# A change to a kernel

A Trainium2 kernel in Tile for eight cores. Each change is traced through the code before it is run; then its result is given, and at the end why.

## The inputs

From the reference program:

~~~python
kernel_name = 'mk_cond_resid_d2_seqx_r4_274de9'
~~~

The reference program's inputs, by name, type and shape, before any split over the cores:

~~~text
x: bfloat16 [4, 512, 512]
cond_2048: bfloat16 [4, 512]
L0_cond_rms_weight: bfloat16 [512]
L0_cond_Wk: bfloat16 [512, 512]
L0_cond_Wo: bfloat16 [512, 512]
L0_cond_ln_gamma: bfloat16 [512]
L0_cond_ln_beta: bfloat16 [512]
L1_cond_ada_w: bfloat16 [512, 3072]
L1_cond_ada_b: bfloat16 [3072]
L1_cond_qkv_w: bfloat16 [512, 6144]
L1_cond_qkv_b: bfloat16 [6144]
L1_cond_out_w: bfloat16 [2048, 512]
L1_cond_out_b: bfloat16 [512]
L1_cond_ffn_w1: bfloat16 [512, 2048]
L1_cond_ffn_b1: bfloat16 [2048]
L1_cond_ffn_w2: bfloat16 [2048, 512]
L1_cond_ffn_b2: bfloat16 [512]
~~~

## The kernel

This version passes the check below.

~~~python
import contextlib
import concourse.bass as bass
import concourse.tile as tile
from concourse import mybir
from concourse.masks import make_identity
from concourse.libnrt import PhysicalAddress, get_dma_mask_from_physical, logical_to_physical_core_id
BF = mybir.dt.bfloat16
F32 = mybir.dt.float32
I32 = mybir.dt.int32
ALU = mybir.AluOpType
ACTF = mybir.ActivationFunctionType
AX = mybir.AxisListType
ET = mybir.EngineType
GROUPS = [list(range(8))]
def input_shard_spec():
    return {"x": (("core_a", "core_b"), None, None)}
def kernel(tc, ins, outs):
    nc = tc.nc
    ins = {k: v[tuple(slice(None) for _ in v.shape)] for k, v in ins.items()}
    x_in = ins["x"]
    cond = ins["cond_2048"]
    out = outs[0]
    xflat = x_in.flatten_outer_dims()
    with (
        tc.sbuf_pool(name="const", bufs=1) as cp,
        tc.sbuf_pool(name="work", bufs=1) as wp,
        tc.psum_pool(name="ps", bufs=1) as pp,
        contextlib.ExitStack() as front,
    ):
        ap = front.enter_context(tc.sbuf_pool(name="ada", bufs=1))
        early = contextlib.ExitStack()
        fp = early.enter_context(tc.sbuf_pool(name="front", bufs=1))
        def psum(tag, shape, dt=F32, bufs=2):
            return pp.tile(shape, dt, name=tag, tag=tag, bufs=bufs)
        coll = contextlib.ExitStack()
        x1T = cp.tile([128, 2, 4, 256], BF, name="x1T")
        send = cp.tile([128, 8, 256], BF, name="send")
        otown = cp.tile([128, 8, 256], BF, name="otown")
        otpeer = cp.tile([128, 8, 256], BF, name="otpeer")
        ev0 = cp.tile([128, 8, 512], BF, name="ev0")
        ev1 = cp.tile([128, 2, 8, 256], BF, name="ev1")
        def swap(dst, src, sem):
            for arm in tc.SwitchCoreId([ET.Pool], n=128):
                me = arm.pa.phys
                pa = PhysicalAddress.from_phys(me ^ 1)
                cc.remote_dma(dst, src, remote_sem=cc.sems[sem], pid=pa.pnc, routing_id=pa.rid,
                              dma_engine_mask=get_dma_mask_from_physical(me, pa.phys))
            cc.wait_inc(cc.sems[sem], 16, acquire=[dst])
        cc = coll.enter_context(tc.collective(replica_groups=GROUPS, shared_outs=[x1T[:], otpeer[:], ev0[:], ev1[:]], sems=8))
        man = contextlib.ExitStack()
        man.enter_context(tc.manual_schedule(engines={ET.PE, ET.DVE, ET.Activation, ET.Pool, ET.SP}))
        ident = cp.tile([128, 128], BF, name="ident")
        ones_f = cp.tile([128, 128], F32, name="ones_f")
        ones_b = cp.tile([1, 128], BF, name="ones_b")
        epsc = cp.tile([128, 1], F32, name="epsc")
        warm = fp.tile([128, 512], BF, name="warm")
        ind = cp.tile([128, 4, 8], BF, name="ind")
        nc.vector.memset(warm[:], 0.0)
        nc.vector.memset(ind[:], 0.0)
        for j in range(4):
            nc.vector.memset(ind[0:64, j, 2 * j : 2 * j + 1], 1.0)
            nc.vector.memset(ind[64:128, j, 2 * j + 1 : 2 * j + 2], 1.0)
        nc.vector.memset(epsc[:], 1e-6)
        nc.vector.memset(ones_f[:], 1.0)
        nc.vector.memset(ones_b[:], 1.0)
        wk_sb = fp.tile([128, 4, 512], BF, name="wk_sb")
        x_all = fp.tile([128, 4, 512], BF, name="x_all")
        wo_sb = fp.tile([128, 4, 512], BF, name="wo_sb")
        x_sb = fp.tile([128, 2, 512], BF, name="x_sb")
        gb = fp.tile([128, 2, 512], BF, name="gb")
        rowsa = cp.tile([36, 128], BF, name="rowsa")
        rowsb = cp.tile([40, 128], BF, name="rowsb")
        biasbc = cp.tile([128, 2, 512], BF, name="biasbc")
        adabrow = cp.tile([1, 2, 512], BF, name="adabrow")
        ada_sb = ap.tile([128, 4, 3072], BF, name="ada_sb")
        qw_sb = cp.tile([128, 4, 3, 1024], BF, name="qw_sb")
        ow_sb = cp.tile([128, 16, 512], BF, name="ow_sb")
        w1_sb = cp.tile([128, 4, 2048], BF, name="w1_sb")
        adav = ins["L1_cond_ada_w"].rearrange("(k p) c -> p k c", p=128)
        qwv = ins["L1_cond_qkv_w"].rearrange("(k p) (s c) -> p k s c", p=128, s=3)
        qkvb = ins["L1_cond_qkv_b"].rearrange("(s a p) -> a s p", s=3, p=128)
        ow = ins["L1_cond_out_w"]
        nc.scalar.dma_start(out=wk_sb[:], in_=ins["L0_cond_Wk"].rearrange("(j p) d -> p j d", p=128))
        nc.scalar.dma_start(out=rowsa[0:4, :], in_=ins["L0_cond_rms_weight"].rearrange("(a p) -> a p", p=128))
        nc.scalar.dma_start(out=rowsa[4:8, :], in_=cond[1, :].rearrange("(a p) -> a p", p=128))
        nc.scalar.dma_start(out=rowsa[12:36, :], in_=ins["L1_cond_ada_b"].rearrange("(a p) -> a p", p=128))
        nc.scalar.preload_act_table_set("natural_log_exp_and_others")
        pid = nc.partition_id(engines=[ET.SP, ET.Pool])
        hh = pid % 2
        bidx = pid // 2
        nc.sync.dma_start(out=x_all[:], in_=xflat.rearrange("(j p) d -> p j d", p=128))
        nc.sync.dma_start(out=rowsa[8:12, :], in_=cond[bass.ds(bidx, 1), :].rearrange("o (a p) -> (o a) p", p=128))
        nc.sync.dma_start(out=wo_sb[:], in_=ins["L0_cond_Wo"].rearrange("(j p) d -> p j d", p=128))
        nc.sync.dma_start(out=x_sb[:], in_=xflat[bass.ds(hh * 256, 256), :].rearrange("(j p) d -> p j d", p=128))
        for j, name in enumerate(("L0_cond_ln_gamma", "L0_cond_ln_beta")):
            nc.sync.dma_start(out=gb[:, j, :], in_=ins[name].unsqueeze(0).to_broadcast([128, 512]))
        nc.sync.dma_start(out=ada_sb[:, :, 0:1024], in_=adav[:, :, 0:1024])
        for s in (2, 0, 1):
            nc.sync.dma_start(out=qw_sb[:, :, s, 0:512], in_=qwv[:, :, s, bass.ds(hh * 1024, 512)])
        make_identity(nc, ident[:])
        for s in range(3):
            nc.gpsimd.dma_start(out=rowsb[8 * s : 8 * s + 8, :], in_=qkvb[bass.ds(hh * 8, 8), s, :])
        nc.gpsimd.dma_start(out=rowsb[24:40, :], in_=ins["L1_cond_ffn_b1"].rearrange("(a p) -> a p", p=128))
        def dummy(n, w=512):
            p = psum("o", [128, 512], bufs=1)
            for _ in range(n):
                nc.tensor.matmul(p[:, 0:w], lhsT=warm[:, 0:128], rhs=warm[:, 0:w], start=True, stop=True)
        wkT = fp.tile([128, 4, 512], BF, name="wkT")
        woT = fp.tile([128, 4, 512], BF, name="woT")
        cols = cp.tile([128, 36], F32, name="cols")
        condc = cp.tile([128, 4], BF, name="condc")
        condbc = cp.tile([128, 4, 128], BF, name="condbc")
        rwq = cp.tile([128, 4], F32, name="rwq")
        blkb = cp.tile([128, 4, 8], BF, name="blkb")
        kst = cp.tile([128, 4, 16], F32, name="kst")
        sm = cp.tile([128, 64], F32, name="sm")
        bw = fp.tile([8, 512], BF, name="bw")
        wl = cp.tile([8, 128], BF, name="wl")
        xb = fp.tile([128, 2, 512], F32, name="xb")
        def wtrans(w_src, w_dst, c):
            pt = psum("tp", [128, 512], BF)
            for j in range(4):
                nc.tensor.transpose(pt[:, j * 128 : (j + 1) * 128], w_src[:, j, c * 128 : (c + 1) * 128], ident[:])
            if c % 2 == 0:
                nc.vector.tensor_copy(w_dst[:, c, :], pt[:])
            else:
                nc.scalar.copy(w_dst[:, c, :], pt[:])
        ksum = fp.tile([128, 16], F32, name="ksum")
        rsx = cp.tile([128, 2], F32, name="rsx")
        bwm = cp.tile([8, 1], F32, name="bwm")
        wlf = fp.tile([8, 128], F32, name="wlf")
        dummy(8)
        for c in range(4):
            wtrans(wk_sb, wkT, c)
        pb = psum("mm", [128, 4, 8])
        for c in range(4):
            for j in range(4):
                nc.tensor.matmul(pb[:, c, :], lhsT=x_all[:, j, c * 128 : (c + 1) * 128], rhs=ind[:, j, :], start=(j == 0), stop=(j == 3))
        nc.vector.tensor_copy(blkb[:], pb[:])
        pc = psum("mm", [128, 36], BF)
        nc.tensor.transpose(pc[:], rowsa[:], ident[0:36, 0:36])
        nc.vector.tensor_copy(cols[:], pc[:])
        nc.vector.tensor_tensor(rwq[:], cols[:, 0:4], cols[:, 4:8], op=ALU.mult)
        dummy(1)
        pk = psum("mm", [128, 4, 8])
        for c in range(4):
            for k in range(4):
                nc.tensor.matmul(pk[:, c, :], lhsT=wkT[:, k, c * 128 : (c + 1) * 128], rhs=blkb[:, k, :], start=(k == 0), stop=(k == 3))
        nc.scalar.activation(kst[:, :, 0:8], pk[:], ACTF.Square)
        nc.vector.tensor_tensor(kst[:, :, 8:16], pk[:], rwq[:].unsqueeze(2).to_broadcast([128, 4, 8]), op=ALU.mult)
        nc.vector.tensor_reduce(ksum[:], kst[:].rearrange("p k n -> p n k"), axis=AX.X, op=ALU.add)
        nc.gpsimd.tensor_copy(condbc[:], cols[:, 8:12].unsqueeze(2).to_broadcast([128, 4, 128]))
        for j in range(2):
            nc.gpsimd.tensor_tensor(xb[:, j, :], x_sb[:, j, :], gb[:, 1, :], op=ALU.add)
        wtrans(wo_sb, woT, 0)
        wtrans(wo_sb, woT, 1)
        dummy(2)
        nc.vector.tensor_reduce(rsx[:, 0:1], x_sb[:, 0, :], axis=AX.X, op=ALU.add)
        ps_ = psum("mm", [128, 16])
        nc.tensor.matmul(ps_[:], lhsT=ones_f[:], rhs=ksum[:], start=True, stop=True)
        nc.scalar.activation(sm[:, 0:8], ps_[:, 0:8], ACTF.Ln, bias=epsc[:], scale=1.0 / 512)
        nc.scalar.activation(sm[:, 32:40], sm[:, 0:8], ACTF.Exp, scale=-0.5)
        wtrans(wo_sb, woT, 2)
        wtrans(wo_sb, woT, 3)
        nc.vector.tensor_tensor(sm[:, 8:16], sm[:, 32:40], ps_[:, 8:16], op=ALU.mult)
        nc.vector.tensor_reduce(sm[:, 16:17], sm[:, 8:16], axis=AX.X, op=ALU.max, negate=True)
        nc.scalar.activation(sm[:, 24:32], sm[:, 8:16], ACTF.Exp, bias=sm[:, 16:17], scale=1.0, accum_out=sm[:, 17:18])
        nc.vector.tensor_reduce(rsx[:, 1:2], x_sb[:, 1, :], axis=AX.X, op=ALU.add)
        nc.vector.tensor_copy(condc[:], cols[:, 8:12])
        nc.vector.reciprocal(sm[:, 18:19], sm[:, 17:18])
        nc.vector.tensor_tensor(sm[0:8, 48:56], sm[0:8, 24:32], ident[0:8, 0:8], op=ALU.mult)
        nc.vector.tensor_reduce(sm[0:8, 19:20], sm[0:8, 48:56], axis=AX.X, op=ALU.add)
        nc.vector.tensor_scalar(wl[:], sm[0:8, 19:20].to_broadcast([8, 128]), sm[0:8, 18:19], None, op0=ALU.mult)
        pbw = psum("mm", [8, 512])
        for k in range(4):
            nc.tensor.matmul(pbw[:], lhsT=blkb[:, k, :], rhs=woT[:, k, :], start=(k == 0), stop=(k == 3))
        nc.scalar.activation(bw[:], pbw[:], ACTF.Identity, accum_out=bwm[:])
        nc.vector.tensor_copy(wlf[:], wl[:])
        px = [psum("s", [128, 512], bufs=3) for j in range(2)]
        pxa = [psum("tp", [128, 512]) for j in range(2)]
        for p in pxa, px:
            for j in range(2):
                nc.tensor.matmul(p[j][:], lhsT=ident[:], rhs=x_sb[:, j, :], start=True, stop=False)
        pm = psum("mm", [128, 1])
        nc.tensor.matmul(pm[:], lhsT=wlf[:], rhs=bwm[:], start=True, stop=True)
        for j in range(2):
            for p in pxa, px:
                nc.tensor.matmul(p[j][:], lhsT=wl[:], rhs=bw[:], start=False, stop=True)
        adac = cp.tile([128, 24], F32, name="adac")
        def ada_cols(c0, n):
            pa = psum("o", [128, 8], bufs=1)
            for c in range(n):
                for k in range(4):
                    nc.tensor.matmul(pa[:, c : c + 1], lhsT=ada_sb[:, k, (c0 + c) * 128 : (c0 + c + 1) * 128], rhs=condc[:, k : k + 1], start=(k == 0), stop=(k == 3))
            nc.vector.tensor_tensor(adac[:, c0 : c0 + n], pa[:, 0:n], cols[:, 12 + c0 : 12 + c0 + n], op=ALU.add)
            nc.vector.tensor_scalar(adac[:, c0 + 4 : c0 + 8], adac[:, c0 + 4 : c0 + 8], 1.0, None, op0=ALU.add)
        x2 = cp.tile([128, 2, 512], F32, name="x2")
        def rstd(dst, tmp, var, scale=1.0):
            nc.scalar.activation(tmp, var, ACTF.Ln, bias=epsc[:], scale=scale)
            nc.scalar.activation(dst, tmp, ACTF.Exp, scale=-0.5)
        def bn(s, src):
            st = wp.tile([128, 6], F32, name="st", tag="st", bufs=4)
            nc.vector.bn_stats(st[:], src)
            nc.vector.bn_aggr(s[:, 0:2], st[:])
        def rsqrt(u, xv, w):
            ui, xi = u.bitcast(I32), xv.bitcast(I32)
            nc.vector.tensor_scalar(ui, xi, 1, None, op0=ALU.logical_shift_right)
            nc.vector.tensor_scalar(ui, ui, -1, 0x5F3759DF, op0=ALU.mult, op1=ALU.add)
            for c in (3.0, 12.0):
                nc.vector.scalar_tensor_tensor(w, u, xv, u, op0=ALU.mult, op1=ALU.mult)
                nc.vector.scalar_tensor_tensor(u, w, c, u, op0=ALU.subtract, op1=ALU.mult)
        def lnstat():
            return wp.tile([128, 8], F32, name="lnst", tag="lnst", bufs=4)
        def ln_norm(s, src):
            xn = wp.tile([128, 512], BF, name="xn", tag="xn", bufs=2)
            nc.vector.tensor_scalar(xn[:], src, s[:, 0:1], s[:, 3:4], op0=ALU.subtract, op1=ALU.mult)
            return xn
        def ln_T(xn, dst, t0, sh, sc):
            for half in range(2):
                pt = psum("tp", [128, 2, 128], BF)
                for c in (0, 1):
                    cc_ = 2 * half + c
                    nc.tensor.transpose(pt[:, c, :], xn[:, cc_ * 128 : (cc_ + 1) * 128], ident[:])
                for c in (0, 1):
                    cc_ = 2 * half + c
                    d = dst[:, cc_, t0 : t0 + 128]
                    if half == 0:
                        nc.vector.tensor_scalar(d, pt[:, c, :], adac[:, sc + cc_ : sc + cc_ + 1], adac[:, sh + cc_ : sh + cc_ + 1], op0=ALU.mult, op1=ALU.add)
                    else:
                        nc.scalar.activation(d, pt[:, c, :], ACTF.Identity, bias=adac[:, sh + cc_ : sh + cc_ + 1], scale=adac[:, sc + cc_ : sc + cc_ + 1])
        nm = cp.tile([128, 16], F32, name="nm")
        nc.vector.tensor_scalar(nm[:, 0:2], rsx[:], pm[:], -1.0 / 512, op0=ALU.add, op1=ALU.mult)
        tt = [wp.tile([128, 512], F32, name="t", tag="t", bufs=2) for j in range(2)]
        sq = fp.tile([128, 512], BF, name="sq")
        for j in range(2):
            nc.scalar.activation(sq[:], pxa[j][:], ACTF.Square, bias=nm[:, j : j + 1], scale=1.0, accum_out=nm[:, 2 + j : 3 + j])
            rstd(nm[:, 6 + j : 7 + j], nm[:, 4 + j : 5 + j], nm[:, 2 + j : 3 + j], 1.0 / 512)
        for j in range(2):
            nc.vector.scalar_tensor_tensor(tt[j][:], px[j][:], nm[:, j : j + 1], gb[:, 0, :], op0=ALU.add, op1=ALU.mult)
        l1 = [lnstat(), lnstat()]
        nc.vector.scalar_tensor_tensor(x2[:, 0, :], tt[0][:], nm[:, 6:7], xb[:, 0, :], op0=ALU.mult, op1=ALU.add, accum_out=nm[:, 8:9])
        nc.vector.scalar_tensor_tensor(x2[:, 1, :], tt[1][:], nm[:, 7:8], xb[:, 1, :], op0=ALU.mult, op1=ALU.add)
        nc.vector.tensor_scalar(l1[0][:, 4:5], nm[:, 8:9], -1.0 / 512, None, op0=ALU.mult)
        nc.vector.tensor_scalar(l1[0][:, 0:1], nm[:, 8:9], 1.0 / 512, None, op0=ALU.mult)
        bn(l1[1], x2[:, 1, :])
        nc.scalar.activation(sq[:], x2[:, 0, :], ACTF.Square, bias=l1[0][:, 4:5], scale=1.0, accum_out=l1[0][:, 5:6])
        rstd(l1[0][:, 3:4], l1[0][:, 2:3], l1[0][:, 5:6], 1.0 / 512)
        rstd(l1[1][:, 3:4], l1[1][:, 2:3], l1[1][:, 1:2])
        ada_cols(0, 8)
        dummy(9)
        xn = [ln_norm(l1[j], x2[:, j, :]) for j in range(2)]
        ln_T(xn[0], x1T[:, 0], 0, 0, 4)
        dummy(2)
        ln_T(xn[1], x1T[:, 0], 128, 0, 4)
        dummy(3)
        pcb = psum("mm", [128, 40], BF)
        nc.tensor.transpose(pcb[:], rowsb[:], ident[0:40, 0:40])
        colsb = cp.tile([128, 40], F32, name="colsb")
        nc.vector.tensor_copy(colsb[:], pcb[:])
        swap(x1T[:, 1], x1T[:, 0], 0)
        for j, name in enumerate(("L1_cond_out_b", "L1_cond_ffn_b2")):
            nc.gpsimd.dma_start(out=biasbc[:, j, :], in_=ins[name].unsqueeze(0).to_broadcast([128, 512]))
        for gi, c0 in ((0, 1024), (1, 2560)):
            nc.gpsimd.dma_start(out=adabrow[:, gi, :], in_=ins["L1_cond_ada_b"][c0 : c0 + 512].unsqueeze(0))
        for s in (2, 0, 1):
            nc.gpsimd.dma_start(out=qw_sb[:, :, s, 512:1024], in_=qwv[:, :, s, bass.ds(hh * 1024 + 512, 512)])
        nc.gpsimd.dma_start(out=ada_sb[:, :, 1024:3072], in_=adav[:, :, 1024:3072])
        nc.gpsimd.dma_start(out=ow_sb[:, 0:8, :], in_=ow[bass.ds(hh * 1024, 1024), :].rearrange("(a p) d -> p a d", p=128))
        nc.gpsimd.dma_start(out=ow_sb[:, 8:16, :], in_=ow[bass.ds((1 - hh) * 1024, 1024), :].rearrange("(a p) d -> p a d", p=128))
        nc.gpsimd.dma_start(out=w1_sb[:], in_=ins["L1_cond_ffn_w1"].rearrange("(k p) c -> p k c", p=128))
        early.close()
        lp = front.enter_context(tc.sbuf_pool(name="late", bufs=1, reuse_waits="tile"))
        w2_sb = lp.tile([128, 16, 512], BF, name="w2_sb")
        nc.gpsimd.dma_start(out=w2_sb[:], in_=ins["L1_cond_ffn_w2"].rearrange("(k p) c -> p k c", p=128))
        man.close()
        gates = cp.tile([128, 2, 512], F32, name="gates")
        def gate_rows(gi):
            c0 = (1024, 2560)[gi]
            pg = psum("s", [128, 512], bufs=3)
            for k in range(4):
                nc.tensor.matmul(pg[:], lhsT=condbc[:, k, :], rhs=ada_sb[:, k, c0 : c0 + 512], start=(k == 0), stop=False)
            nc.tensor.matmul(pg[:], lhsT=ones_b[:], rhs=adabrow[:, gi, :], start=False, stop=True)
            nc.scalar.copy(gates[:, gi, :], pg[:])
        SCALE = 128.0 ** -0.5
        v_sb = cp.tile([128, 2, 4, 512], BF, name="v_sb")
        qT, kT = {}, {}
        def qk_evac(h, s, p):
            t = wp.tile([128, 512], BF, name=f"qk{s}", tag=f"qk{s}", bufs=3)
            b = colsb[:, 8 * s + h : 8 * s + h + 1]
            if s == 0:
                nc.vector.tensor_scalar(t[:], p[:], b, SCALE, op0=ALU.add, op1=ALU.mult)
                qT[h] = t
            else:
                nc.scalar.activation(t[:], p[:], ACTF.Identity, bias=b, scale=1.0)
                kT[h] = t
        def qk(h, s):
            p = psum("mm", [128, 512])
            for k in range(4):
                nc.tensor.matmul(p[:], lhsT=qw_sb[:, k, s, h * 128 : (h + 1) * 128], rhs=x1T[:, :, k, :], start=(k == 0), stop=(k == 3))
            qk_evac(h, s, p)
        def qk_half(h, s, half, p):
            for k in range(4):
                nc.tensor.matmul(p[:, half * 256 : half * 256 + 256], lhsT=qw_sb[:, k, s, h * 128 : (h + 1) * 128], rhs=x1T[:, half, k, :], start=(k == 0), stop=(k == 3))
        def vproj(g, j):
            p = psum("mm", [128, 512])
            for k in range(4):
                lhsT = x1T[:, j // 2, k, (j % 2) * 128 : (j % 2 + 1) * 128]
                nc.tensor.matmul(p[:], lhsT=lhsT, rhs=qw_sb[:, k, 2, g * 512 : (g + 1) * 512], start=(k == 0), stop=(k == 3))
            nc.scalar.copy(v_sb[:, g, j, :], p[:])
        P, ST = {}, {}
        def score(h, i):
            if i == 0:
                ST[h] = wp.tile([128, 12], F32, name="sst", tag="sst", bufs=3)
            s = ST[h]
            p = psum("s", [128, 512], bufs=3)
            nc.tensor.matmul(p[:], lhsT=qT[h][:, i * 128 : (i + 1) * 128], rhs=kT[h][:], start=True, stop=True)
            nc.vector.tensor_reduce(s[:, i : i + 1], p[:], axis=AX.X, op=ALU.max, negate=True)
            pr = wp.tile([128, 512], BF, name="pr", tag="pr", bufs=4)
            nc.scalar.activation(pr[:], p[:], ACTF.Exp, bias=s[:, i : i + 1], scale=1.0, accum_out=s[:, 4 + i : 5 + i])
            nc.vector.reciprocal(s[:, 8 + i : 9 + i], s[:, 4 + i : 5 + i])
            pn = wp.tile([128, 512], BF, name="pn", tag="pn", bufs=8)
            nc.vector.tensor_scalar(pn[:], pr[:], s[:, 8 + i : 9 + i], None, op0=ALU.mult)
            P[h, i] = pn
        PT = {}
        def ptrans(h, j):
            pt = psum("tp", [128, 512], BF)
            for i in range(4):
                nc.tensor.transpose(pt[:, i * 128 : (i + 1) * 128], P[h, i][:, j * 128 : (j + 1) * 128], ident[:])
            ptb = wp.tile([128, 512], BF, name="ptb", tag="ptb", bufs=4)
            if j % 2 == 0:
                nc.vector.tensor_copy(ptb[:], pt[:])
            else:
                nc.scalar.copy(ptb[:], pt[:])
            PT[h, j] = ptb
        PO = {}
        def pv(h, j):
            if j == 0:
                PO[h] = psum("o", [128, 512], bufs=1)
            po = PO[h]
            nc.tensor.matmul(po[:], lhsT=v_sb[:, h // 4, j, (h % 4) * 128 : (h % 4 + 1) * 128], rhs=PT[h, j][:], start=(j == 0), stop=(j == 3))
            if j == 3:
                b = colsb[:, 16 + h : 17 + h]
                nc.vector.tensor_scalar(send[:, h, :], po[:, 256:512], b, None, op0=ALU.add)
                nc.scalar.activation(otown[:, h, :], po[:, 0:256], ACTF.Identity, bias=b, scale=1.0)
        acc = {}
        def oproj(i, heads):
            if i not in acc:
                acc[i] = psum("mm", [128, 512])
            for a in heads:
                s_ = otown if a < 8 else otpeer
                nc.tensor.matmul(acc[i][:], lhsT=s_[:, a % 8, i * 128 : (i + 1) * 128], rhs=ow_sb[:, a, :], start=(a == 0), stop=(a == 15))
        vproj(0, 0)
        vproj(0, 1)
        pq = [psum("mm", [128, 512]) for s in range(2)]
        for half in range(2):
            for s in range(2):
                qk_half(0, s, half, pq[s])
                if half == 1:
                    qk_evac(0, s, pq[s])
        vproj(0, 2)
        score(0, 0)
        score(0, 1)
        vproj(0, 3)
        score(0, 2)
        score(0, 3)
        qk(1, 0)
        qk(1, 1)
        extra = {
            (0, 2): lambda: vproj(1, 0),
            (0, 3): lambda: vproj(1, 1),
            (1, 2): lambda: vproj(1, 2),
            (1, 3): lambda: vproj(1, 3),
            (1, 1): lambda: gate_rows(0),
                        (6, 1): lambda: oproj(0, range(0, 6)),
            (7, 0): lambda: (oproj(0, range(8, 14)), oproj(0, (6,))),
            (7, 2): lambda: oproj(1, range(0, 4)),
            (7, 3): lambda: oproj(1, range(8, 14)),
        }
        x2g = cp.tile([128, 2, 512], F32, name="x2g")
        x2hl = cp.tile([128, 2, 512], BF, name="x2hl")
        def fold_bias(gi, dst):
            gbias = wp.tile([128, 512], F32, name="gbias", tag="gbias", bufs=1)
            nc.gpsimd.tensor_tensor(gbias[:], biasbc[:, gi, :], gates[:, gi, :], op=ALU.mult)
            for i in range(2):
                nc.gpsimd.tensor_tensor(dst[:, i, :], x2[:, i, :], gbias[:], op=ALU.add)
        def fold_gate(heads):
            for a in heads:
                nc.gpsimd.tensor_tensor(ow_sb[:, a, :], ow_sb[:, a, :], gates[:, 0, :], op=ALU.mult)
        for h in range(8):
            if 2 <= h < 6:
                fold_gate(range((h - 2) * 4, (h - 2) * 4 + 4))
            if h == 6:
                fold_bias(0, x2g)
                nc.gpsimd.tensor_copy(x2hl[:, 0, :], x2g[:, 0, :])
                nc.gpsimd.tensor_tensor(x2hl[:, 1, :], x2g[:, 0, :], x2hl[:, 0, :], op=ALU.subtract)
            for i in range(4):
                if h + 1 < 8:
                    score(h + 1, i)
                ptrans(h, i)
                if h + 2 < 8 and i < 2:
                    qk(h + 2, i)
                if (h, i) in extra:
                    extra[h, i]()
                if i >= 1:
                    pv(h, i - 1)
            pv(h, 3)
            if h % 2 == 1:
                swap(otpeer[:, h - 1 : h + 1, :], send[:, h - 1 : h + 1, :], 1 + h // 2)
        for e in range(2):
            nc.tensor.matmul(acc[0][:], lhsT=ident[:], rhs=x2hl[:, e, :], start=False, stop=False)
        oproj(0, (7, 14, 15))
        x3 = lp.tile([128, 2, 512], F32, name="x3")
        x2T = lp.tile([128, 2, 4, 128], BF, name="x2T")
        man.enter_context(tc.manual_schedule(engines={ET.PE, ET.DVE, ET.Activation}))
        ls = [lnstat(), lnstat()]
        bn(ls[0], acc[0][:])
        rstd(ls[0][:, 3:4], ls[0][:, 2:3], ls[0][:, 1:2])
        nc.scalar.preload_act_table(ACTF.Gelu)
        ada_cols(12, 8)
        gate_rows(1)
        xn = ln_norm(ls[0], acc[0][:])
        ln_T(xn, x2T[:, 0], 0, 12, 16)
        nc.scalar.copy(x3[:, 0, :], acc[0][:])
        oproj(1, (4, 5, 6, 7, 14, 15))
        nc.vector.tensor_tensor(x3[:, 1, :], acc[1][:], x2g[:, 1, :], op=ALU.add)
        bn(ls[1], x3[:, 1, :])
        nc.vector.tensor_scalar(ls[1][:, 2:3], ls[1][:, 1:2], 256.0, 256e-6, op0=ALU.mult, op1=ALU.add)
        rsqrt(ls[1][:, 3:4], ls[1][:, 2:3], ls[1][:, 4:5])
        xn1 = ln_norm(ls[1], x3[:, 1, :])
        fold_bias(1, x2)
        for i in range(2):
            nc.gpsimd.tensor_tensor(x3[:, i, :], x3[:, i, :], x2[:, i, :], op=ALU.add)
        hT = lp.tile([128, 2, 16, 128], BF, name="hT")
        fin = lp.tile([128, 2, 512], BF, name="fin")
        ov = out[:, :, :].flatten_outer_dims().rearrange("(r i p) d -> i p r d", r=8, i=2, p=128)
        def gather(i, c0, w, slots, sem):
            for arm in tc.SwitchCoreId([ET.Pool], n=256):
                base = arm.logical - arm.logical % 8
                phys = [logical_to_physical_core_id(base + r, arm.node_id_4, trn_type="TRN2") for r in range(8)]
                me = arm.logical % 8
                if me == 0:
                    total = sum(bin(get_dma_mask_from_physical(phys[r], phys[0])).count("1") for r in range(1, 8))
                    cc.wait_inc(cc.sems[sem], total, acquire=[slots])
                else:
                    pa = PhysicalAddress.from_phys(phys[0], node_id=arm.node_id_4)
                    cc.remote_dma(slots[:, me, :], fin[:, i, c0 : c0 + w], remote_sem=cc.sems[sem], pid=pa.pnc, routing_id=pa.rid,
                                  dma_engine_mask=get_dma_mask_from_physical(phys[me], phys[0]))
            nc.scalar.dma_start(out=ov[i, :, 0, c0 : c0 + w], in_=fin[:, i, c0 : c0 + w])
            with tc.If(pid == 0):
                nc.sync.dma_start(out=ov[i, :, 1:8, c0 : c0 + w], in_=slots[:, 1:8, :])
        for i in range(2):
            for m in range(16):
                p = psum(("s", "s", "s", "tp", "tp")[m % 5], [128, 128], bufs=3 if m % 5 < 3 else 2)
                for k in range(4):
                    nc.tensor.matmul(p[:], lhsT=w1_sb[:, k, m * 128 : (m + 1) * 128], rhs=x2T[:, i, k, :], start=(k == 0), stop=(k == 3))
                nc.scalar.activation(hT[:, i, m, :], p[:], ACTF.Gelu, bias=colsb[:, 24 + m : 25 + m], scale=1.0)
                if i == 0 and m == 13:
                    ln_T(xn1, x2T[:, 1], 0, 12, 16)
            for c0, w, slots, sem in ((0, 512, ev0[:], 5),) if i == 0 else ((0, 256, ev1[:, 0], 6), (256, 256, ev1[:, 1], 7)):
                p = psum("mm", [128, w])
                for m in range(16):
                    nc.tensor.matmul(p[:], lhsT=hT[:, i, m, :], rhs=w2_sb[:, m, c0 : c0 + w], start=(m == 0), stop=(m == 15))
                t = wp.tile([128, w], F32, name="t", tag="t", bufs=2)
                nc.vector.tensor_tensor(t[:], p[:], gates[:, 1, c0 : c0 + w], op=ALU.mult)
                nc.vector.tensor_tensor(fin[:, i, c0 : c0 + w], t[:], x3[:, i, c0 : c0 + w], op=ALU.add)
                gather(i, c0, w, slots, sem)
        man.close()
        coll.close()
~~~

## The check

Each version is built for the chip and then run in the instruction-level simulator with its race detector on. The run must end, and the outputs must be finite and agree with the reference within bounds. A version can fail by a data race, a semaphore race, a deadlock, NaN or inf, wrong values, a read of memory that it has not written, or a refusal by the build. The simulator fills memory that was never written with NaN and refuses most reads of bytes that still belong to an earlier tile. Tile gives a tile its slot at its first write; tiles of one tag take their slots in the order in which the code first writes them, while other ready work may be reordered; a deadlock over slots is found when the kernel is built.

## Change 1, to the kernel above

~~~diff
--- before.py
+++ after.py
@@ -187,8 +187,8 @@
             for p in pxa, px:
                 nc.tensor.matmul(p[j][:], lhsT=wl[:], rhs=bw[:], start=False, stop=True)
         adac = cp.tile([128, 24], F32, name="adac")
-        def ada_cols(c0, n):
-            pa = psum("o", [128, 8], bufs=1)
+        def ada_cols(c0, n, tag="mm", bufs=2):
+            pa = psum(tag, [128, 8], bufs=bufs)
             for c in range(n):
                 for k in range(4):
                     nc.tensor.matmul(pa[:, c : c + 1], lhsT=ada_sb[:, k, (c0 + c) * 128 : (c0 + c + 1) * 128], rhs=condc[:, k : k + 1], start=(k == 0), stop=(k == 3))
@@ -276,7 +276,7 @@
         gates = cp.tile([128, 2, 512], F32, name="gates")
         def gate_rows(gi):
             c0 = (1024, 2560)[gi]
-            pg = psum("s", [128, 512], bufs=3)
+            pg = psum("mm", [128, 512])
             for k in range(4):
                 nc.tensor.matmul(pg[:], lhsT=condbc[:, k, :], rhs=ada_sb[:, k, c0 : c0 + 512], start=(k == 0), stop=False)
             nc.tensor.matmul(pg[:], lhsT=ones_b[:], rhs=adabrow[:, gi, :], start=False, stop=True)
@@ -370,11 +370,11 @@
             (0, 3): lambda: vproj(1, 1),
             (1, 2): lambda: vproj(1, 2),
             (1, 3): lambda: vproj(1, 3),
-            (1, 1): lambda: gate_rows(0),
+            (1, 0): lambda: gate_rows(0),
+            (2, 2): lambda: gate_rows(1),
                         (6, 1): lambda: oproj(0, range(0, 6)),
             (7, 0): lambda: (oproj(0, range(8, 14)), oproj(0, (6,))),
             (7, 2): lambda: oproj(1, range(0, 4)),
-            (7, 3): lambda: oproj(1, range(8, 14)),
         }
         x2g = cp.tile([128, 2, 512], F32, name="x2g")
         x2hl = cp.tile([128, 2, 512], BF, name="x2hl")
@@ -383,16 +383,19 @@
             nc.gpsimd.tensor_tensor(gbias[:], biasbc[:, gi, :], gates[:, gi, :], op=ALU.mult)
             for i in range(2):
                 nc.gpsimd.tensor_tensor(dst[:, i, :], x2[:, i, :], gbias[:], op=ALU.add)
-        def fold_gate(heads):
-            for a in heads:
-                nc.gpsimd.tensor_tensor(ow_sb[:, a, :], ow_sb[:, a, :], gates[:, 0, :], op=ALU.mult)
+        def fold_gate(w, gi, rows):
+            for a in rows:
+                nc.gpsimd.tensor_tensor(w[:, a, :], w[:, a, :], gates[:, gi, :], op=ALU.mult)
         for h in range(8):
-            if 2 <= h < 6:
-                fold_gate(range((h - 2) * 4, (h - 2) * 4 + 4))
-            if h == 6:
+            if h == 1:
+                fold_gate(ow_sb, 0, range(16))
+            if h == 2:
                 fold_bias(0, x2g)
                 nc.gpsimd.tensor_copy(x2hl[:, 0, :], x2g[:, 0, :])
                 nc.gpsimd.tensor_tensor(x2hl[:, 1, :], x2g[:, 0, :], x2hl[:, 0, :], op=ALU.subtract)
+            if h == 4:
+                fold_bias(1, x2)
+                fold_gate(w2_sb, 1, range(16))
             for i in range(4):
                 if h + 1 < 8:
                     score(h + 1, i)
@@ -408,28 +411,27 @@
                 swap(otpeer[:, h - 1 : h + 1, :], send[:, h - 1 : h + 1, :], 1 + h // 2)
         for e in range(2):
             nc.tensor.matmul(acc[0][:], lhsT=ident[:], rhs=x2hl[:, e, :], start=False, stop=False)
+        man.enter_context(tc.manual_schedule(engines={ET.PE, ET.DVE, ET.Activation}))
+        dummy(4)
         oproj(0, (7, 14, 15))
         x3 = lp.tile([128, 2, 512], F32, name="x3")
         x2T = lp.tile([128, 2, 4, 128], BF, name="x2T")
-        man.enter_context(tc.manual_schedule(engines={ET.PE, ET.DVE, ET.Activation}))
         ls = [lnstat(), lnstat()]
         bn(ls[0], acc[0][:])
         rstd(ls[0][:, 3:4], ls[0][:, 2:3], ls[0][:, 1:2])
         nc.scalar.preload_act_table(ACTF.Gelu)
-        ada_cols(12, 8)
-        gate_rows(1)
+        ada_cols(12, 8, "o", 1)
+        oproj(1, range(4, 10))
         xn = ln_norm(ls[0], acc[0][:])
         ln_T(xn, x2T[:, 0], 0, 12, 16)
-        nc.scalar.copy(x3[:, 0, :], acc[0][:])
-        oproj(1, (4, 5, 6, 7, 14, 15))
+        oproj(1, range(10, 16))
         nc.vector.tensor_tensor(x3[:, 1, :], acc[1][:], x2g[:, 1, :], op=ALU.add)
         bn(ls[1], x3[:, 1, :])
         nc.vector.tensor_scalar(ls[1][:, 2:3], ls[1][:, 1:2], 256.0, 256e-6, op0=ALU.mult, op1=ALU.add)
         rsqrt(ls[1][:, 3:4], ls[1][:, 2:3], ls[1][:, 4:5])
         xn1 = ln_norm(ls[1], x3[:, 1, :])
-        fold_bias(1, x2)
-        for i in range(2):
-            nc.gpsimd.tensor_tensor(x3[:, i, :], x3[:, i, :], x2[:, i, :], op=ALU.add)
+        nc.vector.tensor_tensor(x3[:, 0, :], acc[0][:], x2[:, 0, :], op=ALU.add)
+        nc.gpsimd.tensor_tensor(x3[:, 1, :], x3[:, 1, :], x2[:, 1, :], op=ALU.add)
         hT = lp.tile([128, 2, 16, 128], BF, name="hT")
         fin = lp.tile([128, 2, 512], BF, name="fin")
         ov = out[:, :, :].flatten_outer_dims().rearrange("(r i p) d -> i p r d", r=8, i=2, p=128)
@@ -445,7 +447,7 @@
                     pa = PhysicalAddress.from_phys(phys[0], node_id=arm.node_id_4)
                     cc.remote_dma(slots[:, me, :], fin[:, i, c0 : c0 + w], remote_sem=cc.sems[sem], pid=pa.pnc, routing_id=pa.rid,
                                   dma_engine_mask=get_dma_mask_from_physical(phys[me], phys[0]))
-            nc.scalar.dma_start(out=ov[i, :, 0, c0 : c0 + w], in_=fin[:, i, c0 : c0 + w])
+            nc.sync.dma_start(out=ov[i, :, 0, c0 : c0 + w], in_=fin[:, i, c0 : c0 + w])
             with tc.If(pid == 0):
                 nc.sync.dma_start(out=ov[i, :, 1:8, c0 : c0 + w], in_=slots[:, 1:8, :])
         for i in range(2):
@@ -454,15 +456,13 @@
                 for k in range(4):
                     nc.tensor.matmul(p[:], lhsT=w1_sb[:, k, m * 128 : (m + 1) * 128], rhs=x2T[:, i, k, :], start=(k == 0), stop=(k == 3))
                 nc.scalar.activation(hT[:, i, m, :], p[:], ACTF.Gelu, bias=colsb[:, 24 + m : 25 + m], scale=1.0)
-                if i == 0 and m == 13:
-                    ln_T(xn1, x2T[:, 1], 0, 12, 16)
             for c0, w, slots, sem in ((0, 512, ev0[:], 5),) if i == 0 else ((0, 256, ev1[:, 0], 6), (256, 256, ev1[:, 1], 7)):
                 p = psum("mm", [128, w])
                 for m in range(16):
                     nc.tensor.matmul(p[:], lhsT=hT[:, i, m, :], rhs=w2_sb[:, m, c0 : c0 + w], start=(m == 0), stop=(m == 15))
-                t = wp.tile([128, w], F32, name="t", tag="t", bufs=2)
-                nc.vector.tensor_tensor(t[:], p[:], gates[:, 1, c0 : c0 + w], op=ALU.mult)
-                nc.vector.tensor_tensor(fin[:, i, c0 : c0 + w], t[:], x3[:, i, c0 : c0 + w], op=ALU.add)
+                    if i == 0 and m == 5:
+                        ln_T(xn1, x2T[:, 1], 0, 12, 16)
+                nc.vector.tensor_tensor(fin[:, i, c0 : c0 + w], p[:], x3[:, i, c0 : c0 + w], op=ALU.add)
                 gather(i, c0, w, slots, sem)
         man.close()
         coll.close()
~~~

### Trace

1. The hunks, in the diff's order.
 - `ada_cols` takes a tag and a buffer count, default "mm"/2. The early call `ada_cols(0, 8)` therefore moves from PSUM tag "o" to "mm".
 - `gate_rows` moves its PSUM tile from tag "s" (3) to "mm" (2).
 - `extra`: `gate_rows(0)` moves from (1, 1) to (1, 0), `gate_rows(1)` is added at (2, 2), and `oproj(1, range(8, 14))` at (7, 3) is removed.
 - `fold_gate` takes a weight, a gate index and rows. `ow_sb` is folded at h == 1, `fold_bias(0, x2g)` runs at h == 2, and `fold_bias(1, x2)` with the `w2_sb` fold runs at h == 4.
 - Tail: manual scheduling is entered earlier, `dummy(4)` is added, `ada_cols(12, 8, "o", 1)` is called, and head ranges are rearranged. x3[:, 0] becomes one DVE add of `acc[0]` and `x2`.
 - The output store of slot 0 moves from the scalar queue to sync.
 - FFN: `ln_T(xn1, ...)` moves into the second matmul loop at m == 5, and the gate multiply and tile `t` are dropped.

2. Early `ada_cols(0, 8)` on "mm". The preceding "mm" tiles are `pbw` (read by the Identity activation) and `pm` (read by `nc.vector.tensor_scalar(nm[:, 0:2], rsx[:], pm[:], ...)`). Both reads are coded before `ada_cols(0, 8)`. The new tile takes `pbw`'s slot and the following `pcb` takes `pm`'s. The shape [128, 8] F32 is 32 bytes, within one bank. Each column group starts with k == 0 and finishes before the next column starts, so clearing the bank's bits harms no open group.

3. `gate_rows` on "mm". At (1, 0) the code has already run `score(2, 0)`, `ptrans(1, 0)` and `qk(3, 0)`, and the "mm" tile of `qk` is evacuated by `qk_evac`. The gate tile is evacuated by `nc.scalar.copy(gates[:, gi, :], pg[:])`. At (2, 2) there is no `qk` (i < 2 is required). No "mm" tile is held long before `acc[0]` at (6, 1), so two slots turn over freely.

4. Who writes `gates[:, 0, :]` before its first read? `gates` is allocated by `gates = cp.tile([128, 2, 512], F32, name="gates")`, and its only writer is the copy in `gate_rows`. Before the head loop `gate_rows` is only defined, and the `extra` entries are lambdas that have not run. Walking the loop by hand:
 - h = 0: no fold. i = 0 and 1 have no extra entry; (0, 2) and (0, 3) run `vproj(1, 0)` and `vproj(1, 1)`. `gates` has not been written.
 - h = 1, top of the body: `if h == 1: fold_gate(ow_sb, 0, range(16))` issues 16 Pool multiplies, each reading `gates[:, 0, :]`.
 - h = 1, i = 0: only now does `if (h, i) in extra: extra[h, i]()` reach (1, 0) and trace `gate_rows(0)`, the first write.

5. Can scheduling save this? Tile derives dependencies from the traced access order. A read traced before a write gives a write-after-read edge: the ACT copy into `gates[:, 0, :]` must follow the Pool reads. Reordering of ready work therefore cannot put the write first. In the code before the change, the write was at (1, 1) and the first fold at the top of h = 2, so the order was write then read. The diff advanced the write by one trip of i but the fold by a whole head, crossing it.

6. Could earlier bytes stand in? `gates` is a single tile of a bufs=1 pool with its own name, and no memset touches it. The 16 reads per partition row cover all 512 columns of memory holding no gate. In the simulator, unwritten memory is NaN. The fold would write the result into all 16 rows of `ow_sb`, which feed every `oproj`.

7. The other folds. `fold_bias(0, x2g)` at the top of h = 2 reads `gates[:, 0]` after (1, 0): written. `fold_bias(1, x2)` and the `w2_sb` fold at h = 4 read `gates[:, 1]` after (2, 2): written. `x2` is updated in place after `x2g` has been formed at h = 2, and the earlier layer-norm reads lie before the loop. `w2_sb` is loaded by its DMA before `man.close()`. These operands are all SBUF, so Pool may read them.

8. Output projection coverage. `acc[0]` gets 0–5 at (6, 1), 8–13 and 6 at (7, 0), two identity matmuls, then 7, 14, 15: sixteen heads, start at a = 0, stop at 15. `acc[1]` gets 0–3, then 4–9, then 10–15: sixteen as well. They hold both "mm" slots, which is why the late `ada_cols` uses "o". `dummy(4)` takes "o" after `PO[7]` is evacuated at `pv(7, 3)`, and the late `ada_cols` follows it. No slot cycle appears here.

9. x3 and the FFN. `nc.vector.tensor_tensor(x3[:, 0, :], acc[0][:], x2[:, 0, :], op=ALU.add)` has one PSUM input; the Trainium skill's PSUM page permits at most one tensor input from PSUM for VectorE. The same holds for the `fin` add. With `w2_sb` scaled by column, `p` already carries the gate, so dropping the multiply keeps the algebra. The first two FFN "mm" tiles wait for `acc[0]` and `acc[1]`, whose last readers are the x3 adds, placed earlier on DVE.

10. `ln_T(xn1, ...)` at m == 5 uses "tp" while an "mm" group is open. Its banks differ, so that group's bits survive. The "tp" slots are freed by the Gelus for m = 13 and 14, which come earlier in the ACT order. `x2T[:, 1]` is written before i = 1 reads it.

11. The sync store reads `fin` after the DVE write, and Tile supplies the wait. The two stores into `ov` cover row 0 and rows 1–8 separately.

12. Ranking: the only fault found is the read of `gates[:, 0, :]` at the top of h = 1 ahead of its sole writer at (1, 0). It holds on every schedule, and it precedes the changed tail. The expected failure is a read of never-written memory, whether reported at the read itself or through the NaN fill. An explicit NaN report or a build refusal is a less likely form of the same fault.

Verdict before the run: it reads memory that it has not written, or goes out of bounds (chance of passing: 3 in 100).

### Result

The version read memory that it had not written, or went out of bounds.

~~~text
concourse.bass_interp.WorkerFailure: Worker process crashed during simulation: 1 (exit code 1), 2 (exit code 1), 3 (exit code 1), 4 (exit code 1), 5 (exit code 1), 6 (exit code 1), 7 (exit code 1), 8 (exit code 1)
Worker 1 raised RuntimeError: Attempt to read data for sbuf tensor gates_594 (id: 60) accessed memory that's uninitialized
(The other workers' errors are in this exception's `raised`, and on stderr.)
~~~

## Trying a fix

Step 4 found it: `gates_594` (id 60) is `gates`, read by `fold_gate(ow_sb, 0, range(16))` before `gate_rows(0)`; all 8 workers crash, and worker 1's error names it. The fold belongs at h == 2. Separately, tail `dummy(4)` reads `warm` after `early.close()`; live `x2hl` replaces it.

~~~diff
--- before.py
+++ after.py
@@ -102,8 +102,8 @@
             nc.gpsimd.dma_start(out=rowsb[8 * s : 8 * s + 8, :], in_=qkvb[bass.ds(hh * 8, 8), s, :])
         nc.gpsimd.dma_start(out=rowsb[24:40, :], in_=ins["L1_cond_ffn_b1"].rearrange("(a p) -> a p", p=128))
-        def dummy(n, w=512):
+        def dummy(n, w=512, src=warm):
             p = psum("o", [128, 512], bufs=1)
             for _ in range(n):
-                nc.tensor.matmul(p[:, 0:w], lhsT=warm[:, 0:128], rhs=warm[:, 0:w], start=True, stop=True)
+                nc.tensor.matmul(p[:, 0:w], lhsT=src[:, 0:128], rhs=src[:, 0:w], start=True, stop=True)
         wkT = fp.tile([128, 4, 512], BF, name="wkT")
         woT = fp.tile([128, 4, 512], BF, name="woT")
@@ -388,7 +388,6 @@
                 nc.gpsimd.tensor_tensor(w[:, a, :], w[:, a, :], gates[:, gi, :], op=ALU.mult)
         for h in range(8):
-            if h == 1:
+            if h == 2:
                 fold_gate(ow_sb, 0, range(16))
-            if h == 2:
                 fold_bias(0, x2g)
                 nc.gpsimd.tensor_copy(x2hl[:, 0, :], x2g[:, 0, :])
@@ -413,5 +412,5 @@
             nc.tensor.matmul(acc[0][:], lhsT=ident[:], rhs=x2hl[:, e, :], start=False, stop=False)
         man.enter_context(tc.manual_schedule(engines={ET.PE, ET.DVE, ET.Activation}))
-        dummy(4)
+        dummy(4, src=x2hl[:, 0, :])
         oproj(0, (7, 14, 15))
         x3 = lp.tile([128, 2, 512], F32, name="x3")
~~~

The copy at (1, 0) now precedes all 16 folds at h == 2, and these precede the first `oproj` at (6, 1). `x2hl` is written and live when `dummy(4)` runs, has the needed 512 columns, and costs no SBUF. `dummy` writes only the unread "o" tile. The remaining risks are the bf16 rounding of the folded `w2_sb` and a tail fault that the first crash hid. Chance of passing: 85 in 100.

The patched version passed the check.

The patch cures the fault: the pass, not repeated on a chip, confirms that the folds work after the copy. It keeps the 16-row fold but gives up its start one head earlier; moving the `gate_rows(0)` entry to an h = 0 key such as (0, 1) would likely keep that start. The `dummy` hunks are unproven: no run tested them alone, and the first stopped at `gates`, so none shows a fault from `warm`.

## Why change 1 failed

The rule is that a tile's first write must stand in trace order before its first read. It comes from the code's order and the message. A copy traced after the Pool multiplies is a later write that must follow them, so scheduling cannot put it ahead. Before the change the write came at (1, 1) and the first fold at the top of h = 2, which protected these lines. On a chip (not run) the code would scale `ow_sb` by leftover SBUF bytes, so harm follows.

The trace in hindsight. The forecast was right. Step 4 decided it, walking h = 0 and h = 1 by hand, and step 5 rightly ruled out rescheduling. Step 11 is false where it says "row 0 and rows 1–8": `ov[i, :, 1:8, ...]` covers rows 1 to 7, with r = 8 rows in all. The result settles step 12's doubt about how the fault appears: the build went through, and the simulator stopped at the read of `gates`, with no NaN report. Step 8 follows the "o" slot of `dummy(4)` but does not look at its operand `warm`, whose pool `early.close()` has closed. The findings of steps 7, 8 and 10 on PSUM tags, head coverage and the tail agree with the patched version, which passes and changes only the operand of `dummy(4)` there. No step rested on left-out lines.

To carry over. When a change moves both a producer called through a table of lambdas and its consumer within one loop, walk the trips in code order and check that the producer's call comes before the consumer's line, in the same trip or an earlier one.
